# A change to a kernel

A Trainium2 kernel in raw Bass. Each change is traced through the code before it is run; then its result is given, and at the end why.

## The inputs

From the reference program:

~~~python
kernel_name = 'mk_xattn_seq_d2_seqx_r8_a694d0'
~~~

The reference program's inputs, by name, type and shape:

~~~text
x: float32 [16, 256, 128]
ctx_1024: float32 [16, 1601, 128]
mask_BxSxS_ik0: int32 [16, 256, 256]
mask_BxSxS2_if1: int32 [16, 256, 1601]
L0_xattn_sa_wq: float32 [128, 128]
L0_xattn_sa_bq: float32 [128]
L0_xattn_sa_wk: float32 [128, 128]
L0_xattn_sa_bk: float32 [128]
L0_xattn_sa_wv: float32 [128, 128]
L0_xattn_sa_bv: float32 [128]
L0_xattn_sa_wo: float32 [128, 128]
L0_xattn_sa_bo: float32 [128]
L0_xattn_ca_wq: float32 [128, 128]
L0_xattn_ca_bq: float32 [128]
L0_xattn_ca_wk: float32 [128, 128]
L0_xattn_ca_bk: float32 [128]
L0_xattn_ca_wv: float32 [128, 128]
L0_xattn_ca_bv: float32 [128]
L0_xattn_ca_wo: float32 [128, 128]
L0_xattn_ca_bo: float32 [128]
L0_xattn_ln1_g: float32 [128]
L0_xattn_ln1_b: float32 [128]
L0_xattn_ln2_g: float32 [128]
L0_xattn_ln2_b: float32 [128]
L0_xattn_ln3_g: float32 [128]
L0_xattn_ln3_b: float32 [128]
L0_xattn_router_w: float32 [128, 8]
L0_xattn_router_b: float32 [8]
L0_xattn_e_w1: float32 [8, 128, 512]
L0_xattn_e_b1: float32 [8, 512]
L0_xattn_e_w2: float32 [8, 512, 128]
L0_xattn_e_b2: float32 [8, 128]
L1_xattn_norm1_w: float32 [128]
L1_xattn_norm2_w: float32 [128]
L1_xattn_norm3_w: float32 [128]
L1_xattn_sa_wq: float32 [128, 128]
L1_xattn_sa_wk: float32 [128, 128]
L1_xattn_sa_wv: float32 [128, 128]
L1_xattn_sa_wo: float32 [128, 128]
L1_xattn_ca_wq: float32 [128, 128]
L1_xattn_ca_wk: float32 [128, 128]
L1_xattn_ca_wv: float32 [128, 128]
L1_xattn_ca_wo: float32 [128, 128]
L1_xattn_gate_w: float32 [8, 128]
L1_xattn_exp_w1: float32 [8, 512, 128]
L1_xattn_exp_w2: float32 [8, 128, 512]
L1_xattn_sh_w1: float32 [512, 128]
L1_xattn_sh_w2: float32 [128, 512]
~~~

## The kernel

This version passes the check below.

~~~python
from contextlib import ExitStack
import numpy as np
import concourse.bass as bass
from concourse import mybir
F32 = mybir.dt.float32
F32R = mybir.dt.float32r
BF16 = mybir.dt.bfloat16
I32 = mybir.dt.int32
U32 = mybir.dt.uint32
ALU = mybir.AluOpType
ACT = mybir.ActivationFunctionType
AX = mybir.AxisListType.X
B, S, D, SK = 16, 256, 128, 1601
H, HD = 16, 8
P = 128
QT = S // P
HG = 4
NG = H // HG
GR = HG * HD
QROWS = 3 * GR
MROW = QROWS
KROWS = QROWS + 1
VW = HD + 1
VCOLS = H * VW
VPAD = 32 - VW
CHUNK = 402
E0, E1, FF, TOPK = 8, 8, 512, 2
NF = FF // P
EPS = 1e-5
BIG = 2.0 ** 100
SCALE = float(1.0 / np.sqrt(np.float32(HD)))
PAIRS = B // 2
def spans(n, step):
    return [(a, min(step, n - a)) for a in range(0, n, step)]
class Counter:
    def __init__(self, ctx, nc, name, clock, engine, step=1, usual=0.2, latency=0.1):
        self.sem, self.step, self.value = ctx.enter_context(nc.semaphore(name)), step, 0
        self.clock, self.engine, self.usual, self.latency = clock, id(engine), usual, latency
    def after(self, instruction, us=None):
        instruction.then_inc(self.sem, self.step)
        self.value += self.step
        self.clock[self.engine] += self.usual if us is None else us
        return (self, self.value, self.clock[self.engine] + self.latency)
class Ring:
    def __init__(self, buffers):
        self.buffers = buffers
        self.restart()
    def restart(self):
        self.free = [(n, None) for n in range(len(self.buffers))]
    def take(self):
        slot, mark = self.free.pop(0)
        return slot, self.buffers[slot], mark
    def release(self, slot, mark):
        self.free.append((slot, mark))
    def next(self):
        return self.free[0][1] if self.free else None
def at(*marks):
    return max((mark[2] for mark in marks if mark is not None), default=0.0)
def alternate(*streams):
    ready = [0.0] * len(streams)
    live = list(range(len(streams)))
    while live:
        k = min(live, key=lambda n: ready[n])
        try:
            ready[k] = next(streams[k])
        except StopIteration:
            live.remove(k)
            continue
        yield min(ready[n] for n in live)
def chain(*steps):
    for one in steps:
        yield from one
def build(nc, t, out):
    with ExitStack() as ctx:
        program(ctx, nc, t, out)
def program(ctx, nc, t, out):
    pe, dve, act, pool, sp = nc.tensor, nc.vector, nc.scalar, nc.gpsimd, nc.sync
    def sb(name, shape, dtype=F32):
        return ctx.enter_context(nc.sbuf_tensor(name, shape, dtype))
    ident = sb("ident", [P, P])
    ident_b = sb("ident_b", [P, P], BF16)
    head_sel = sb("head_sel", [QROWS, HG])
    iota = sb("iota", [P, E0])
    causal_q = sb("causal_q", [P, QT, S], BF16)
    causal_k = sb("causal_k", [P, QT, S], BF16)
    w_split = sb("w_split", [P, 2, 3, NG, QROWS])
    w_key = sb("w_key", [P, 2, D])
    w_val = sb("w_val", [P, 2, 2, VCOLS])
    w_out = sb("w_out", [P, 2, 2, D])
    b_q = sb("b_q", [QROWS, 2, 3, NG])
    b_k = sb("b_k", [P, 2])
    b_val = sb("b_val", [P, 2, 2, VCOLS])
    rows = sb("rows", [P, 13, D])
    router = sb("router", [P, 2, E0])
    router_b = sb("router_b", [P, E0])
    b_hid = sb("b_hid", [P, E0, NF])
    b_eo = sb("b_eo", [E0, D])
    halves = sb("halves", [P, 2])
    context_in = Ring([sb("ctxT", [P, SK])])
    split_keys = Ring([(sb("k_hi", [P, SK], F32R), sb("k_lo", [P, SK], F32R))])
    mask_words = Ring([sb("mask_words", [P, 7 * S], I32)])
    probs = Ring([sb(f"probs{n}", [P, HG, S]) for n in range(3)])
    hidden = Ring([sb(f"hidden{n}", [P, NF, S]) for n in range(2)])
    q_diag = Ring([sb(f"q_diag{n}", [KROWS, HG, S], F32R) for n in range(3)])
    experts = Ring([sb(f"expert{n}", [P, 2, FF]) for n in range(3)])
    neg_max_row = Ring([sb(f"neg_max_row{n}", [HG, S], F32R) for n in range(3)])
    junk = sb("junk", [P, 512], BF16)
    mask_bias_q, mask_bias_k = sb("mask_bias_q", [P, QT, SK], BF16), sb("mask_bias_k", [P, 13, S], BF16)
    cross_bias = Ring([(mask_bias_q, mask_bias_k)])
    scores = Ring([ctx.enter_context(nc.psum_tensor(f"scores{n}", [P, HG, S], F32)) for n in range(2)])
    small = Ring([ctx.enter_context(nc.psum_tensor(f"small{n}", [P, 512], F32)) for n in range(3)])
    sums = Ring([ctx.enter_context(nc.psum_tensor(f"sums{n}", [P, 512], F32)) for n in range(1)])
    clock = {id(engine): 0.0 for engine in (pe, dve, act, pool, sp)}
    c_pe = Counter(ctx, nc, "c_pe", clock, pe, usual=0.3)
    c_dve = Counter(ctx, nc, "c_dve", clock, dve)
    c_act = Counter(ctx, nc, "c_act", clock, act, usual=0.45)
    c_pool = Counter(ctx, nc, "c_pool", clock, pool, usual=0.5)
    counters = [c_pe, c_dve, c_act, c_pool]
    def dma_counter(name, engine=sp, latency=2.5):
        c = Counter(ctx, nc, name, clock, engine, 16, usual=0.05, latency=latency)
        counters.append(c)
        return c
    c_ctx, c_mask, c_setup = dma_counter("c_ctx", latency=7.0), dma_counter("c_mask", latency=7.0), dma_counter("c_setup")
    c_expert = [dma_counter(f"c_expert{n}", latency=5.0) for n in range(len(experts.buffers))]
    c_maxrow = [dma_counter(f"c_maxrow{n}", act) for n in range(len(q_diag.buffers))]
    reached = {}
    def wait(engine, *marks):
        for mark in marks:
            if mark is None:
                continue
            counter, value, time = mark
            key = (id(engine), id(counter))
            if reached.get(key, 0) < value:
                engine.wait_ge(counter.sem, value)
                reached[key] = value
            clock[id(engine)] = max(clock[id(engine)], time)
    w_loads = [(ident, "ident"), (head_sel, "head_sel"), (iota, "iota"), (w_split, "w_split"), (w_key, "w_key"), (w_val, "w_val"),
               (w_out, "w_out"), (b_q, "b_q"), (b_k, "b_k"), (b_val, "b_val"), (rows, "rows"),
               (router, "router"), (router_b, "router_b"), (b_hid, "b_hid"), (b_eo, "b_eo"), (halves, "halves")]
    for tile, name in w_loads:
        loaded = c_setup.after(sp.dma_start(tile[:], t[name]))
    for n, name in enumerate(("causal_q", "causal_k")):
        loaded = c_setup.after(sp.dma_start(probs.buffers[n][:, 0:QT, :], t[name]))
    wait(dve, loaded)
    c_dve.after(dve.tensor_copy(causal_q[:], probs.buffers[0][:, 0:QT, :]))
    c_dve.after(dve.tensor_copy(causal_k[:], probs.buffers[1][:, 0:QT, :]))
    c_dve.after(dve.tensor_copy(ident_b[:], ident[:]))
    class Stream:
        def __init__(self, n):
            self.n = n
            self.x = sb(f"x{n}", [P, QT, D])
            self.xT = sb(f"xT{n}", [P, S])
            self.q = sb(f"q{n}", [QROWS, NG, S], F32R)
            self.ks = sb(f"ks{n}", [KROWS, NG, S], F32R)
            self.vs = sb(f"vs{n}", [P, QT * VCOLS + VPAD])
            self.kc = sb(f"kc{n}", [KROWS, NG, SK], F32R)
            self.vc = sb(f"vc{n}", [P, 13 * VCOLS + VPAD])
            self.o = sb(f"o{n}", [P, NG, S])
            self.tmp = sb(f"tmp{n}", [P, QT, D])
            self.tmpT = sb(f"tmpT{n}", [P, S])
            self.chunk_max = sb(f"chunk_max{n}", [P, QT * HG, 4])
            self.neg_max = sb(f"neg_max{n}", [P, QT * HG])
            self.stats = sb(f"stats{n}", [P, QT, 6])
            self.mean_var = sb(f"mean_var{n}", [P, QT, 2])
            self.rstd = sb(f"rstd{n}", [P, QT])
            self.rden = sb(f"rden{n}", [P, QT, H])
            self.lg = sb(f"lg{n}", [P, QT, E0])
            self.top = sb(f"top{n}", [P, QT, 8])
            self.idx = sb(f"idx{n}", [P, QT, 8], U32)
            self.idxf = sb(f"idxf{n}", [P, QT, 8])
            self.gate = sb(f"gate{n}", [P, QT, 4])
            self.pick = sb(f"pick{n}", [P, QT, E0])
            self.comb = sb(f"comb{n}", [P, QT, E0 + 1])
            self.mself_q = sb(f"mself_q{n}", [P, QT, S], BF16)
            self.mself_k = sb(f"mself_k{n}", [P, QT, S], BF16)
            self.c_x = dma_counter(f"c_x{n}")
            self.c_kc = dma_counter(f"c_kc{n}", latency=8.0)
            self.c_out = dma_counter(f"c_out{n}")
        def restart(self):
            self.xT_read = self.ks_read = self.vs_read = self.kc_read = self.vc_read = self.q_read = None
            self.neg_max_read = self.o_read = self.tmp_read = self.tmpT_read = self.comb_read = None
            self.x_ready = self.xT_ready = self.comb_ready = self.kc_ready = self.vc_ready = None
            self.mself_ready = self.mcross_ready = self.mself_read = None
            self.group = {}
    streams = [Stream(0), Stream(1)]
    for st in streams:
        c_dve.after(dve.memset(st.ks[MROW:KROWS].bitcast(F32), 1.0))
        c_dve.after(dve.memset(st.kc[MROW:KROWS].bitcast(F32), 1.0))
        c_dve.after(dve.memset(st.vs[:], 0.0))
        c_dve.after(dve.memset(st.vc[:], 0.0))
    def restart():
        nc.all_engine_barrier()
        for c in counters:
            sp.sem_clear(c.sem)
            c.value = 0
        nc.all_engine_barrier()
        reached.clear()
        for ring in (probs, hidden, q_diag, experts, neg_max_row, scores, small, sums, context_in, split_keys,
                     mask_words):
            ring.restart()
        for st in streams:
            st.restart()
        for engine in clock:
            clock[engine] = 0.0
    restart()
    def until_free(ring):
        later = 0.0
        while not ring.free:
            later = max(later, clock[id(pe)]) + 0.5
            yield later
    def transpose_state(st, source, ready):
        yield at(ready, small.next())
        slot, ps, free = small.take()
        wait(pe, ready, free)
        for qt in range(QT):
            last = pe.transpose(ps[:, qt * P:(qt + 1) * P], source[:, qt, :], ident[:])
        st.tmp_read = turned = c_pe.after(last, 0.45)
        wait(act, turned, st.xT_read)
        st.xT_ready = c_act.after(act.activation(st.xT[:], ps[:, 0:S], ACT.Copy), 0.36)
        small.release(slot, st.xT_ready)
    def inverse_root(st, ready):
        wait(pool, ready)
        return c_pool.after(pool.tensor_tensor(st.rstd[:], st.mean_var[:, :, 1], halves[:], ALU.pow))
    def layer_norm(st, ready, gain, bias):
        wait(dve, ready)
        for qt in range(QT):
            done = c_dve.after(dve.bn_stats(st.stats[:, qt, :], st.x[:, qt, :]))
        wait(dve, done)
        for qt in range(QT):
            done = c_dve.after(dve.bn_aggr(st.mean_var[:, qt, :], st.stats[:, qt, :]))
        wait(dve, done)
        done = c_dve.after(dve.tensor_scalar(st.mean_var[:, :, 1], st.mean_var[:, :, 1], EPS, None, ALU.add))
        rooted = inverse_root(st, done)
        yield at(rooted)
        wait(dve, rooted)
        for qt in range(QT):
            done = c_dve.after(dve.tensor_scalar(st.x[:, qt, :], st.x[:, qt, :], st.mean_var[:, qt, 0:1],
                                                 st.rstd[:, qt:qt + 1], ALU.subtract, ALU.mult))
        wait(dve, done)
        done = c_dve.after(dve.tensor_tensor(st.x[:], st.x[:], wide(rows[:, gain, :], QT), ALU.mult))
        wait(dve, done)
        st.x_ready = c_dve.after(dve.tensor_tensor(st.x[:], st.x[:], wide(rows[:, bias, :], QT), ALU.add), 0.3)
    def wide(ap, n):
        return ap.unsqueeze(1).to_broadcast([ap.shape[0], n, ap.shape[1]])
    def rms_norm(st, ready, gain):
        wait(dve, ready, st.tmp_read)
        for qt in range(QT):
            done = c_dve.after(dve.tensor_tensor_reduce(st.tmp[:, qt, :], st.x[:, qt, :], st.x[:, qt, :], 1.0 / D,
                                                        EPS, ALU.mult, ALU.add, st.mean_var[:, qt, 1:2]))
        rooted = inverse_root(st, done)
        yield at(rooted)
        wait(dve, rooted)
        for qt in range(QT):
            done = c_dve.after(dve.scalar_tensor_tensor(
                out=st.tmp[:, qt, :], in0=st.x[:, qt, :], scalar=st.rstd[:, qt:qt + 1], in1=rows[:, gain, :],
                op0=ALU.mult, op1=ALU.mult))
        st.normed = done
    def project_split(st, weight, bias, dest, lo_rows, dest_free):
        slot, ps, free = scores.take()
        wait(pe, st.xT_ready, free)
        for g in range(NG):
            last = pe.matmul(ps[0:QROWS, g, :], weight[:, g, :], st.xT[:], start=True, stop=True)
        st.xT_read = projected = c_pe.after(last, 1.8)
        wait(dve, projected, *dest_free)
        for g in range(NG):
            high = c_dve.after(dve.tensor_scalar(dest[0:QROWS, g, :], ps[0:QROWS, g, :], bias[:, g:g + 1], None,
                                                 ALU.add), 0.33)
        a, b = lo_rows
        wait(dve, high)
        for g in range(NG):
            done = c_dve.after(dve.scalar_tensor_tensor(
                out=dest[a:b, g, :], in0=ps[a:b, g, :], scalar=bias[a:b, g:g + 1],
                in1=dest[a:b, g, :].bitcast(F32), op0=ALU.add, op1=ALU.subtract), 0.33)
        scores.release(slot, done)
        return done
    def self_values(st, layer):
        slot, ps, free = small.take()
        wait(pe, st.xT_ready, free)
        for kt in range(QT):
            last = pe.matmul(ps[:, kt * VCOLS:(kt + 1) * VCOLS], st.xT[:, kt * P:(kt + 1) * P],
                             w_val[:, layer, 0, :], start=True, stop=True)
        st.xT_read = made = c_pe.after(last, 0.5)
        wait(dve, made, st.vs_read)
        n = QT * VCOLS
        done = c_dve.after(dve.tensor_tensor(st.vs[:, 0:n].rearrange("p (k v) -> p k v", k=QT),
                                             ps[:, 0:n].rearrange("p (k v) -> p k v", k=QT),
                                             wide(b_val[:, layer, 0, :], QT), ALU.add), 0.4)
        small.release(slot, done)
        return done
    def maxima(st, g, keys, keys_ready, n_keys, mask, mask_ready):
        yield from until_free(q_diag)
        slot, qd, free = q_diag.take()
        wait(pool, st.q_ready, free)
        for j in range(HG):
            built = c_pool.after(pool.tensor_scalar(qd[0:QROWS, j, :], st.q[:, g, :].bitcast(F32),
                                                    head_sel[:, j:j + 1], 1.0, ALU.mult, ALU.mult), 0.46)
        if g == NG - 1:
            st.q_read = built
        parts = [(min(k0, max(n_keys - CHUNK, 0)), min(CHUNK, n_keys)) for k0, _ in spans(n_keys, CHUNK)]
        for qt in range(QT):
            for j in range(HG):
                for c, (k0, kn) in enumerate(parts):
                    yield at(built, keys_ready, small.next())
                    pslot, ps, pfree = small.take()
                    wait(pe, built, keys_ready, pfree)
                    made = c_pe.after(pe.matmul(ps[:, 0:kn], qd[0:QROWS, j, qt * P:(qt + 1) * P],
                                                keys[0:QROWS, g, k0:k0 + kn], start=True, stop=True), 0.5 * kn / 1000)
                    wait(dve, made, mask_ready, st.neg_max_read)
                    result = st.chunk_max[:, qt * HG + j, c:c + 1]
                    if mask is None:
                        done = dve.tensor_reduce(result, ps[:, 0:kn], AX, ALU.max)
                    else:
                        done = dve.tensor_tensor_reduce(ps[:, 0:kn], ps[:, 0:kn], mask[:, qt, k0:k0 + kn], 1.0,
                                                        -3e38, ALU.add, ALU.max, result)
                    done = c_dve.after(done, 0.08 + kn / 960)
                    small.release(pslot, done)
        wait(dve, done)
        negated = c_dve.after(dve.tensor_reduce(st.neg_max[:], st.chunk_max[:, :, 0:len(parts)], AX, ALU.max,
                                                negate=True))
        yield at(negated, small.next())
        pslot, ps, pfree = small.take()
        wait(pe, negated, pfree)
        for qt in range(QT):
            last = pe.transpose(ps[0:HG, qt * P:(qt + 1) * P], st.neg_max[:, qt * HG:(qt + 1) * HG], ident[:])
        st.neg_max_read = turned = c_pe.after(last)
        rslot, row, rfree = neg_max_row.take()
        wait(act, turned, rfree)
        copied = c_act.after(act.activation(row[:], ps[0:HG, 0:S], ACT.Copy))
        small.release(pslot, copied)
        wait(act, copied)
        placed = c_maxrow[slot].after(act.dma_start(qd[MROW:KROWS, :, :].bitcast(F32), row[:].bitcast(F32)))
        neg_max_row.release(rslot, placed)
        st.group[g] = (slot, qd, placed)
    def exponentials(st, g, keys, n_keys, values, values_ready, mask):
        slot, qd, placed = st.group[g]
        yield from until_free(sums)
        oslot, acc, ofree = sums.take()
        parts = spans(n_keys, P)
        waiting = []
        def weigh():
            kt, kn, pslot, pr, expd = waiting.pop(0)
            wait(pe, expd)
            if kt == 0:
                wait(pe, ofree, values_ready)
            for j in range(HG):
                v0 = kt * VCOLS + (g * HG + j) * VW
                last = pe.matmul(acc[32 * j:32 * j + 32, 0:S], values[0:kn, v0:v0 + 32], pr[0:kn, j, :],
                                 start=kt == 0, stop=kt == len(parts) - 1)
            st.summed = c_pe.after(last, 0.52)
            probs.release(pslot, st.summed)
        for kt, (k0, kn) in enumerate(parts):
            yield at(placed, scores.next())
            sslot, ps, sfree = scores.take()
            wait(pe, placed, sfree)
            for half in range(2):
                pair = slice(2 * half, 2 * half + 2)
                last = pe.matmul(ps[0:kn, pair, :], keys[:, g, k0:k0 + kn], qd[:, pair, :], start=True,
                                 stop=mask is None)
                if mask is not None:
                    last = pe.matmul(ps[0:kn, pair, :], ident_b[0:kn, 0:kn], wide(mask[0:kn, kt, :], 2),
                                     start=False, stop=True)
            st.keys_read = made = c_pe.after(last, 0.44 if mask is None else 0.88)
            pslot, pr, pfree = probs.take()
            wait(act, made, pfree)
            expd = c_act.after(act.activation(pr[0:kn], ps[0:kn], ACT.Exp, scale=SCALE), 0.9)
            scores.release(sslot, expd)
            waiting.append((kt, kn, pslot, pr, expd))
            if len(waiting) > 1:
                yield at(waiting[0][4], ofree, values_ready)
                weigh()
        q_diag.release(slot, st.keys_read)
        yield at(expd, ofree, values_ready)
        weigh()
        wait(act, st.summed, st.o_read)
        st.o_ready = c_act.after(act.activation(st.o[:, g, :], acc[:, 0:S], ACT.Copy))
        sums.release(oslot, st.o_ready)
    def attention(st, layer, cross, keys, keys_ready, n_keys, values, values_ready, mask_q, mask_k, mask_ready,
                  bias_row, residual_ready):
        wait(pool, residual_ready)
        st.x_ready = c_pool.after(pool.tensor_tensor(st.x[:], st.x[:], wide(rows[:, bias_row, :], QT), ALU.add))
        yield from maxima(st, 0, keys, keys_ready, n_keys, mask_q, mask_ready)
        wait(pe, mask_ready)
        for g in range(NG):
            steps = [exponentials(st, g, keys, n_keys, values, values_ready, mask_k)]
            if g + 1 < NG:
                steps.append(maxima(st, g + 1, keys, keys_ready, n_keys, mask_q, mask_ready))
            yield from alternate(*steps)
        st.values_read = st.summed
        for qt in range(QT):
            yield at(st.o_ready, small.next())
            slot, ps, free = small.take()
            wait(pe, st.o_ready, free)
            for g in range(NG):
                last = pe.transpose(ps[:, g * P:(g + 1) * P], st.o[:, g, qt * P:(qt + 1) * P], ident[:])
            st.o_read = turned = c_pe.after(last, 0.9)
            by_head = ps[:].rearrange("p (h c) -> p h c", h=H)
            wait(dve, turned, st.tmp_read)
            inverted = c_dve.after(dve.reciprocal(st.rden[:, qt, :], by_head[:, :, HD]))
            wait(dve, inverted)
            done = c_dve.after(dve.tensor_tensor(
                st.tmp[:, qt, :].rearrange("p (h c) -> p h c", h=H), by_head[:, :, 0:HD],
                st.rden[:, qt, :].unsqueeze(2).to_broadcast([P, H, HD]), ALU.mult))
            small.release(slot, done)
        yield at(done, small.next())
        slot, ps, free = small.take()
        wait(pe, done, free)
        for qt in range(QT):
            last = pe.transpose(ps[:, qt * P:(qt + 1) * P], st.tmp[:, qt, :], ident[:])
        st.tmp_read = turned = c_pe.after(last)
        wait(act, turned, st.tmpT_read)
        copied = c_act.after(act.activation(st.tmpT[:], ps[:, 0:S], ACT.Copy))
        small.release(slot, copied)
        yield at(copied, small.next())
        slot, ps, free = small.take()
        wait(pe, copied, free)
        for qt in range(QT):
            last = pe.matmul(ps[:, qt * D:(qt + 1) * D], st.tmpT[:, qt * P:(qt + 1) * P],
                             w_out[:, layer, int(cross), :], start=True, stop=True)
        st.tmpT_read = made = c_pe.after(last)
        wait(dve, made, st.x_ready)
        st.x_ready = c_dve.after(dve.tensor_tensor(st.x[:].rearrange("p a d -> p (a d)"), ps[:, 0:QT * D],
                                                   st.x[:].rearrange("p a d -> p (a d)"), ALU.add))
        small.release(slot, st.x_ready)
    def self_attention(st, layer, mask_q, mask_k, mask_ready, bias_row, residual_ready):
        yield at(st.xT_ready, scores.next())
        k_done = project_split(st, w_split[:, layer, 1], b_q[:, layer, 1, :], st.ks, (GR, 2 * GR), [st.ks_read])
        yield at(scores.next())
        st.q_ready = project_split(st, w_split[:, layer, 0], b_q[:, layer, 0, :], st.q, (2 * GR, 3 * GR),
                                   [st.q_read])
        v_done = self_values(st, layer)
        yield from attention(st, layer, False, st.ks, k_done, S, st.vs, v_done, mask_q, mask_k, mask_ready,
                             bias_row, residual_ready)
        st.ks_read = st.keys_read
        st.vs_read = st.values_read
    def cross_attention(st, layer, mask_q, mask_k, mask_ready, bias_row, residual_ready):
        yield at(st.xT_ready, scores.next())
        st.q_ready = project_split(st, w_split[:, layer, 2], b_q[:, layer, 2, :], st.q, (2 * GR, 3 * GR),
                                   [st.q_read])
        yield from attention(st, layer, True, st.kc, st.kc_ready, SK, st.vc, st.vc_ready, mask_q, mask_k,
                             mask_ready, bias_row, residual_ready)
        st.kc_read = st.keys_read
        st.vc_read = st.values_read
    def context(st, layer, batch):
        yield from until_free(context_in)
        cslot, ctxT, cfree = context_in.take()
        wait(sp, cfree)
        loaded = c_ctx.after(sp.dma_start(ctxT[:], t["ctxT"][bass.ds(batch, 1)].rearrange("a p n -> (a p) n")))
        yield from until_free(split_keys)
        kslot, (k_hi, k_lo), kfree = split_keys.take()
        for k0, kn in spans(SK, CHUNK):
            yield at(loaded, kfree, small.next())
            slot, ps, free = small.take()
            wait(pe, loaded, free)
            made = c_pe.after(pe.matmul(ps[:, 0:kn], w_key[:, layer, :], ctxT[:, k0:k0 + kn], start=True,
                                        stop=True), 0.75)
            wait(dve, made, kfree)
            high = c_dve.after(dve.tensor_scalar(k_hi[:, k0:k0 + kn], ps[:, 0:kn], b_k[:, layer:layer + 1], None,
                                                 ALU.add), 0.5)
            wait(dve, high)
            low = c_dve.after(dve.scalar_tensor_tensor(
                out=k_lo[:, k0:k0 + kn], in0=ps[:, 0:kn], scalar=b_k[:, layer:layer + 1],
                in1=k_hi[:, k0:k0 + kn].bitcast(F32), op0=ALU.add, op1=ALU.subtract), 0.55)
            small.release(slot, low)
        wait(sp, low, st.kc_read)
        for g in range(NG):
            for part, source in enumerate((k_hi, k_lo, k_hi)):
                st.kc_ready = st.c_kc.after(sp.dma_start(st.kc[part * GR:(part + 1) * GR, g, :].bitcast(F32),
                                                         source[g * GR:(g + 1) * GR, :].bitcast(F32)))
        split_keys.release(kslot, st.kc_ready)
        tiles = spans(SK, P)
        for first in range(0, len(tiles), 3):
            some = tiles[first:first + 3]
            kn = some[0][1]
            yield at(loaded, small.next())
            slot, ps, free = small.take()
            wait(pe, loaded, free)
            for n, (k0, _) in enumerate(some):
                last = pe.matmul(ps[0:kn, n * VCOLS:(n + 1) * VCOLS], ctxT[:, k0:k0 + kn], w_val[:, layer, 1, :],
                                 start=True, stop=True)
            made = c_pe.after(last, 0.8)
            wait(dve, made, st.vc_read)
            w = len(some)
            st.vc_ready = c_dve.after(dve.tensor_tensor(
                st.vc[0:kn, first * VCOLS:(first + w) * VCOLS].rearrange("p (k v) -> p k v", k=w),
                ps[0:kn, 0:w * VCOLS].rearrange("p (k v) -> p k v", k=w),
                wide(b_val[0:kn, layer, 1, :], w), ALU.add), 0.55)
            small.release(slot, st.vc_ready)
        context_in.release(cslot, made)
    def mask_bias(st, source, dest, dest_free):
        k, n = dest.shape[0], dest.shape[1] * dest.shape[2]
        yield from until_free(mask_words)
        slot, words, free = mask_words.take()
        view = words[0:k, 0:n].rearrange("p (a b) -> p a b", a=dest.shape[1])
        wait(sp, free)
        loaded = c_mask.after(sp.dma_start(view, source))
        yield at(loaded)
        wait(dve, loaded, dest_free)
        done = c_dve.after(dve.tensor_scalar(dest, view, 0, -BIG, ALU.is_equal, ALU.mult), 1.0)
        mask_words.release(slot, done)
        st.masked = done
    def masks(st, batch):
        b = bass.ds(batch, 1)
        yield from mask_bias(st, t["mself"][b].rearrange("a (q p) k -> (a p) q k", p=P), st.mself_q[:],
                  st.mself_read)
        yield from mask_bias(st, t["mselfT"][b].rearrange("a (q p) k -> (a p) q k", p=P), st.mself_k[:],
                                   None)
        st.mself_ready = st.masked
        yield from until_free(cross_bias)
        _, _, masks_read = cross_bias.take()
        for qt in range(QT):
            yield at(masks_read)
            yield from mask_bias(st, t["mcross"][b, qt * P:(qt + 1) * P, :].rearrange("a p k -> p a k"),
                      mask_bias_q[:, qt:qt + 1, :], masks_read)
        full = SK // P
        for k0, kn in ((0, 6), (6, full - 6)):
            yield from mask_bias(st, t["mcrossT"][b, k0 * P:(k0 + kn) * P, :].rearrange("a (q p) k -> (a p) q k", p=P),
                      mask_bias_k[:, k0:k0 + kn, :], None)
        yield from mask_bias(st, t["mcrossT"][b, full * P:SK, :].rearrange("a p k -> p a k"),
                                    mask_bias_k[0:SK - full * P, full:full + 1, :], None)
        st.mcross_ready = st.masked
    def route(st, layer, ready):
        yield at(st.xT_ready, small.next())
        slot, ps, free = small.take()
        wait(pe, st.xT_ready, free)
        for qt in range(QT):
            last = pe.matmul(ps[:, qt * E0:(qt + 1) * E0], st.xT[:, qt * P:(qt + 1) * P], router[:, layer, :],
                             start=True, stop=True)
        made = c_pe.after(last)
        wait(dve, made)
        logits = ps[:, 0:QT * E0].rearrange("p (q e) -> p q e", q=QT)
        if layer == 0:
            done = c_dve.after(dve.tensor_tensor(st.lg[:], logits, wide(router_b[:], QT), ALU.add))
        else:
            done = c_dve.after(dve.tensor_copy(st.lg[:], logits))
        small.release(slot, done)
        if layer == 0:
            wait(dve, done)
            done = c_dve.after(dve.tensor_reduce(st.gate[:, :, 0], st.lg[:], AX, ALU.max))
            wait(dve, done)
            done = c_dve.after(dve.tensor_tensor(st.lg[:], st.lg[:],
                                                 st.gate[:, :, 0:1].to_broadcast([P, QT, E0]), ALU.subtract))
            wait(act, done)
            done = c_act.after(act.activation(st.lg[:], st.lg[:], ACT.Exp))
            yield at(done)
            wait(dve, done)
            done = c_dve.after(dve.tensor_reduce(st.gate[:, :, 0], st.lg[:], AX, ALU.add))
            wait(dve, done)
            done = c_dve.after(dve.reciprocal(st.gate[:, :, 1], st.gate[:, :, 0]))
            wait(dve, done)
            done = c_dve.after(dve.tensor_tensor(st.lg[:], st.lg[:],
                                                 st.gate[:, :, 1:2].to_broadcast([P, QT, E0]), ALU.mult))
        wait(dve, done)
        for qt in range(QT):
            done = c_dve.after(dve.max(st.top[:, qt, :], st.lg[:, qt, :]))
        wait(dve, done)
        for qt in range(QT):
            done = c_dve.after(dve.max_index(st.idx[:, qt, :], st.top[:, qt, :], st.lg[:, qt, :]))
        found = done
        done = c_dve.after(dve.tensor_tensor(st.gate[:, :, 2], st.top[:, :, 1], st.top[:, :, 0], ALU.subtract))
        wait(act, done)
        done = c_act.after(act.activation(st.gate[:, :, 2], st.gate[:, :, 2], ACT.Exp))
        wait(dve, found)
        turned = c_dve.after(dve.tensor_copy(st.idxf[:], st.idx[:]))
        yield at(done)
        wait(dve, done)
        done = c_dve.after(dve.tensor_scalar(st.gate[:, :, 3], st.gate[:, :, 2], 1.0, None, ALU.add))
        wait(dve, done)
        done = c_dve.after(dve.reciprocal(st.gate[:, :, 0], st.gate[:, :, 3]))
        wait(dve, done)
        if layer == 1:
            done = c_dve.after(dve.tensor_scalar(st.gate[:, :, 0], st.gate[:, :, 0], 0.5, None, ALU.mult))
            wait(dve, done)
        done = c_dve.after(dve.tensor_tensor(st.gate[:, :, 1], st.gate[:, :, 0], st.gate[:, :, 2], ALU.mult))
        wait(dve, done, turned, st.comb_read)
        for qt in range(QT):
            done = c_dve.after(dve.tensor_scalar(st.pick[:, qt, :], iota[:], st.idxf[:, qt, 0:1],
                                                 st.gate[:, qt, 0:1], ALU.is_equal, ALU.mult))
            done = c_dve.after(dve.tensor_scalar(st.comb[:, qt, 0:E0], iota[:], st.idxf[:, qt, 1:2],
                                                 st.gate[:, qt, 1:2], ALU.is_equal, ALU.mult))
        wait(dve, done)
        st.comb_ready = c_dve.after(dve.tensor_tensor(st.comb[:, :, 0:E0], st.comb[:, :, 0:E0], st.pick[:],
                                                      ALU.add))
    def experts_of(st, layer, residual_ready):
        count = E0 if layer == 0 else E1 + 1
        if layer == 0:
            yield at(st.comb_ready, small.next())
            slot, ps, free = small.take()
            wait(pe, st.comb_ready, free)
            for qt in range(QT):
                last = pe.transpose(ps[0:E0, qt * P:(qt + 1) * P], st.comb[:, qt, 0:E0], ident[:])
            st.comb_read = turned = c_pe.after(last)
            wait(act, turned, st.tmpT_read)
            copied = c_act.after(act.activation(st.tmpT[0:E0, :], ps[0:E0, 0:S], ACT.Copy))
            small.release(slot, copied)
            yield at(copied, small.next())
            slot, ps, free = small.take()
            wait(pe, copied, free)
            for qt in range(QT):
                last = pe.matmul(ps[:, qt * D:(qt + 1) * D], st.tmpT[0:E0, qt * P:(qt + 1) * P], b_eo[:],
                                 start=True, stop=True)
            st.tmpT_read = made = c_pe.after(last)
            wait(dve, made, residual_ready)
            flat = st.x[:].rearrange("p a d -> p (a d)")
            residual_ready = c_dve.after(dve.tensor_tensor(flat, ps[:, 0:QT * D], flat, ALU.add))
            small.release(slot, residual_ready)
        loads = []
        def load():
            eslot, weights, wfree = experts.take()
            wait(sp, wfree)
            loads.append((eslot, weights, c_expert[eslot].after(sp.dma_start(
                weights[:].rearrange("p a n -> p (a n)"), t["experts"][layer * E0 + load.e]))))
            load.e += 1
        load.e = 0
        def first(e):
            eslot, weights, loaded = loads.pop(0)
            slot, ps, free = scores.take()
            wait(pe, loaded, st.xT_ready, free)
            for f in range(NF):
                last = pe.matmul(ps[:, f, :], weights[:, 0, f * P:(f + 1) * P], st.xT[:], start=True, stop=True)
            st.xT_read = made = c_pe.after(last, 1.75)
            hslot, hid, hfree = hidden.take()
            wait(act, made, hfree)
            if layer == 0:
                for f in range(NF):
                    ready = c_act.after(act.activation(hid[:, f, :], ps[:, f, :], ACT.Gelu,
                                                       bias=b_hid[:, e, f:f + 1]), 0.36)
            else:
                ready = c_act.after(act.activation(hid[:], ps[:], ACT.Tanh, scale=0.5), 0.9)
                wait(dve, ready)
                ready = c_dve.after(dve.scalar_tensor_tensor(
                    out=hid[:].rearrange("p a b -> p (a b)"), in0=hid[:].rearrange("p a b -> p (a b)"), scalar=1.0,
                    in1=ps[:].rearrange("p a b -> p (a b)"), op0=ALU.add, op1=ALU.mult), 1.3)
            scores.release(slot, ready)
            return e, eslot, weights, hslot, hid, ready
        def second(e, eslot, weights, hslot, hid, ready):
            slot, ps, free = small.take()
            wait(pe, ready, free)
            for qt in range(QT):
                for f in range(NF):
                    last = pe.matmul(ps[:, qt * D:(qt + 1) * D], hid[:, f, qt * P:(qt + 1) * P],
                                     weights[:, 1, f * D:(f + 1) * D], start=f == 0, stop=f == NF - 1)
            made = c_pe.after(last, 1.8)
            hidden.release(hslot, made)
            experts.release(eslot, made)
            wait(dve, made, st.x_ready, residual_ready, st.comb_ready)
            for qt in range(QT):
                st.x_ready = c_dve.after(dve.scalar_tensor_tensor(
                    out=st.x[:, qt, :], in0=ps[:, qt * D:(qt + 1) * D], scalar=st.comb[:, qt, e:e + 1],
                    in1=st.x[:, qt, :], op0=ALU.mult, op1=ALU.add))
            small.release(slot, st.x_ready)
        before = None
        for e in range(count):
            if not loads:
                if before is not None:
                    yield at(before[-1], small.next())
                    second(*before)
                    before = None
                yield from until_free(experts)
                load()
            if load.e < count and experts.free:
                load()
            if not hidden.free and before is not None:
                yield at(before[-1], small.next())
                second(*before)
                before = None
            yield from until_free(hidden)
            yield at(loads[0][2], st.xT_ready, scores.next())
            if not hidden.free:
                yield from until_free(hidden)
            begun = first(e)
            if before is not None:
                yield at(before[-1], small.next())
                second(*before)
            before = begun
        yield at(before[-1], small.next())
        second(*before)
        st.comb_read = st.x_ready
    def first_layer(st, batch, prepare_context):
        b = bass.ds(batch, 1)
        loaded = st.c_x.after(sp.dma_start(st.x[:], t["x"][b].rearrange("a (q p) d -> (a p) q d", p=P)))
        yield from transpose_state(st, st.x, loaded)
        steps = [self_attention(st, 0, causal_q, causal_k, None, 0, st.xT_ready)]
        if prepare_context:
            steps.append(context(st, 0, batch))
        yield from alternate(*steps)
        yield from layer_norm(st, st.x_ready, 4, 5)
        yield from transpose_state(st, st.x, st.x_ready)
        yield from cross_attention(st, 0, None, None, None, 1, st.xT_ready)
        yield from layer_norm(st, st.x_ready, 6, 7)
        yield from transpose_state(st, st.x, st.x_ready)
        yield from route(st, 0, st.x_ready)
        yield from alternate(experts_of(st, 0, st.x_ready), context(st, 1, batch), masks(st, batch))
    def second_layer(st, batch, next_batch):
        yield from layer_norm(st, st.x_ready, 8, 9)
        yield from rms_norm(st, st.x_ready, 10)
        yield from transpose_state(st, st.tmp, st.normed)
        yield from self_attention(st, 1, st.mself_q, st.mself_k, st.mself_ready, 2, st.normed)
        yield from rms_norm(st, st.x_ready, 11)
        yield from transpose_state(st, st.tmp, st.normed)
        yield from cross_attention(st, 1, mask_bias_q, mask_bias_k, st.mcross_ready, 3, st.normed)
        cross_bias.release(0, st.keys_read)
        yield from rms_norm(st, st.x_ready, 12)
        yield from transpose_state(st, st.tmp, st.normed)
        yield from route(st, 1, st.normed)
        wait(dve, st.comb_read)
        st.comb_ready = c_dve.after(dve.memset(st.comb[:, :, E1:E1 + 1], 0.5))
        steps = [experts_of(st, 1, st.x_ready)]
        if next_batch is not None:
            steps.append(context(st, 0, next_batch))
        yield from alternate(*steps)
        yield at(st.x_ready)
        wait(sp, st.x_ready)
        stored = st.c_out.after(sp.dma_start(
            out[bass.ds(batch, 1)].rearrange("a (q p) d -> (a p) q d", p=P), st.x[:]))
        wait(sp, stored)
    def issue(*steps):
        for _ in alternate(*steps):
            pass
    odd, even = streams
    issue(first_layer(even, 0, True), context(odd, 0, 1))
    restart()
    with nc.Fori(0, PAIRS - 1) as i:
        issue(chain(first_layer(odd, i * 2 + 1, False), second_layer(odd, i * 2 + 1, i * 2 + 3)),
              chain(second_layer(even, i * 2, i * 2 + 2), first_layer(even, i * 2 + 2, False)))
        restart()
    issue(chain(first_layer(odd, B - 1, False), second_layer(odd, B - 1, None)), second_layer(even, B - 2, None))
def kernel(**inputs):
    import concourse.bacc as bacc
    from concourse.bass_utils import run_bass_kernel_spmd
    a = {k: np.asarray(v) for k, v in inputs.items()}
    f32 = np.float32
    def layer(n):
        return lambda name: a[f"L{n}_xattn_{name}"]
    l0, l1 = layer(0), layer(1)
    zero = np.zeros(D, f32)
    def values(w):
        padded = np.zeros((D, H, VW), f32)
        padded[:, :, :HD] = w.reshape(D, H, HD)
        return padded.reshape(D, VCOLS)
    def value_bias(b):
        padded = np.ones((H, VW), f32)
        padded[:, :HD] = b.reshape(H, HD)
        return np.broadcast_to(padded.reshape(1, VCOLS), (P, VCOLS))
    def thrice(w):
        return np.repeat(w.reshape(D, NG, 1, GR), 3, axis=2).reshape(D, NG, QROWS)
    def row_bias(b):
        return np.tile(b.reshape(NG, GR).T, (3, 1))
    tri = np.tril(np.ones((S, S), bool))
    causal = np.where(tri, f32(0), f32(-BIG)).astype(f32)
    def tiles(m):
        return m.reshape(QT, P, S).transpose(1, 0, 2)
    def expert(w1, w2):
        return np.concatenate([w1, w2.reshape(NF, P, D).transpose(1, 0, 2).reshape(P, NF * D)], axis=1)
    w1s = [l0("e_w1")[e] for e in range(E0)] + [l1("exp_w1")[e].T for e in range(E1)] + [l1("sh_w1").T]
    w2s = [l0("e_w2")[e] for e in range(E0)] + [l1("exp_w2")[e].T for e in range(E1)] + [l1("sh_w2").T]
    arrays = {
        "x": a["x"],
        "ctxT": a["ctx_1024"].transpose(0, 2, 1),
        "mself": a["mask_BxSxS_ik0"],
        "mselfT": a["mask_BxSxS_ik0"].transpose(0, 2, 1),
        "mcross": a["mask_BxSxS2_if1"],
        "mcrossT": a["mask_BxSxS2_if1"].transpose(0, 2, 1),
        "ident": np.eye(P, dtype=f32),
        "head_sel": np.tile(np.kron(np.eye(HG, dtype=f32), np.ones((HD, 1), f32)), (3, 1)),
        "iota": np.broadcast_to(np.arange(E0, dtype=f32), (P, E0)),
        "causal_q": tiles(causal),
        "causal_k": tiles(causal.T),
        "w_split": np.stack([
            np.stack([thrice(l0("sa_wq")), thrice(l0("sa_wk")), thrice(l0("ca_wq"))]),
            np.stack([thrice(l1("sa_wq").T), thrice(l1("sa_wk").T), thrice(l1("ca_wq").T)]),
        ]).transpose(2, 0, 1, 3, 4),
        "w_key": np.stack([l0("ca_wk"), l1("ca_wk").T], axis=1),
        "w_val": np.stack([np.stack([values(l0("sa_wv")), values(l0("ca_wv"))]),
                           np.stack([values(l1("sa_wv").T), values(l1("ca_wv").T)])]).transpose(2, 0, 1, 3),
        "w_out": np.stack([np.stack([l0("sa_wo"), l0("ca_wo")]),
                           np.stack([l1("sa_wo").T, l1("ca_wo").T])]).transpose(2, 0, 1, 3),
        "b_q": np.stack([np.stack([row_bias(l0("sa_bq")), row_bias(l0("sa_bk")), row_bias(l0("ca_bq"))]),
                         np.stack([row_bias(zero)] * 3)]).transpose(2, 0, 1, 3),
        "b_k": np.stack([l0("ca_bk"), zero], axis=1),
        "b_val": np.stack([np.stack([value_bias(l0("sa_bv")), value_bias(l0("ca_bv"))]),
                           np.stack([value_bias(zero)] * 2)]).transpose(2, 0, 1, 3),
        "rows": np.broadcast_to(np.stack([
            l0("sa_bo"), l0("ca_bo"), zero, zero, l0("ln1_g"), l0("ln1_b"), l0("ln2_g"), l0("ln2_b"), l0("ln3_g"),
            l0("ln3_b"), l1("norm1_w"), l1("norm2_w"), l1("norm3_w")]), (P, 13, D)),
        "router": np.stack([l0("router_w"), l1("gate_w").T], axis=1),
        "router_b": np.broadcast_to(l0("router_b"), (P, E0)),
        "b_hid": l0("e_b1").reshape(E0, NF, P).transpose(2, 0, 1),
        "b_eo": l0("e_b2"),
        "halves": np.full((P, 2), -0.5, f32),
        "experts": np.stack([expert(w1, w2) for w1, w2 in zip(w1s, w2s)]),
    }
    arrays = {k: np.ascontiguousarray(v) for k, v in arrays.items()}
    nc = bacc.Bacc("TRN2", target_bir_lowering=False, num_devices=1, dynamic_dma_scratch_size=1024)
    t = {k: nc.dram_tensor(f"in_{k}", v.shape, mybir.dt.from_np(v.dtype), kind="ExternalInput").ap()
         for k, v in arrays.items()}
    out = nc.dram_tensor("out_x", (B, S, D), F32, kind="ExternalOutput").ap()
    build(nc, t, out)
    r = run_bass_kernel_spmd(nc, [{f"in_{k}": v for k, v in arrays.items()}], core_ids=[0])
    return r.results[0]["out_x"]
~~~

## The check

Each version is built for the chip and then run in the instruction-level simulator with its race detector on. The run must end, and the outputs must be finite and agree with the reference within bounds. A version can fail by a data race, a semaphore race, a deadlock, NaN or inf, wrong values, a read of memory that it has not written, or a refusal by the build. The simulator fills memory that was never written with NaN and refuses most reads of bytes that still belong to an earlier tile.

## Change 1, to the kernel above

~~~diff
--- before.py
+++ after.py
@@ -137,8 +137,8 @@
     w_loads = [(ident, "ident"), (head_sel, "head_sel"), (iota, "iota"), (w_split, "w_split"), (w_key, "w_key"), (w_val, "w_val"),
                (w_out, "w_out"), (b_q, "b_q"), (b_k, "b_k"), (b_val, "b_val"), (rows, "rows"),
                (router, "router"), (router_b, "router_b"), (b_hid, "b_hid"), (b_eo, "b_eo"), (halves, "halves")]
-    for tile, name in w_loads:
-        loaded = c_setup.after(sp.dma_start(tile[:], t[name]))
+    for n, (tile, name) in enumerate(w_loads):
+        loaded = c_setup.after((sp, act)[n % 2].dma_start(tile[:], t[name]))
     for n, name in enumerate(("causal_q", "causal_k")):
         loaded = c_setup.after(sp.dma_start(probs.buffers[n][:, 0:QT, :], t[name]))
     wait(dve, loaded)
@@ -185,9 +185,9 @@
     streams = [Stream(0), Stream(1)]
     for st in streams:
         c_dve.after(dve.memset(st.ks[MROW:KROWS].bitcast(F32), 1.0))
-        c_dve.after(dve.memset(st.kc[MROW:KROWS].bitcast(F32), 1.0))
-        c_dve.after(dve.memset(st.vs[:], 0.0))
-        c_dve.after(dve.memset(st.vc[:], 0.0))
+        c_pool.after(pool.memset(st.kc[MROW:KROWS].bitcast(F32), 1.0))
+        c_dve.after(dve.memset(st.vs[:, QT * VCOLS:], 0.0))
+        c_dve.after(dve.memset(st.vc[:, 12 * VCOLS:], 0.0))
     def restart():
         nc.all_engine_barrier()
         for c in counters:
@@ -290,6 +290,7 @@
     def maxima(st, g, keys, keys_ready, n_keys, mask, mask_ready):
         yield from until_free(q_diag)
         slot, qd, free = q_diag.take()
+        yield at(st.q_ready, free)
         wait(pool, st.q_ready, free)
         for j in range(HG):
             built = c_pool.after(pool.tensor_scalar(qd[0:QROWS, j, :], st.q[:, g, :].bitcast(F32),
@@ -690,11 +691,12 @@
         yield from transpose_state(st, st.x, st.x_ready)
         yield from route(st, 0, st.x_ready)
         yield from alternate(experts_of(st, 0, st.x_ready), context(st, 1, batch), masks(st, batch))
-    def second_layer(st, batch, next_batch):
+    def second_self(st):
         yield from layer_norm(st, st.x_ready, 8, 9)
         yield from rms_norm(st, st.x_ready, 10)
         yield from transpose_state(st, st.tmp, st.normed)
         yield from self_attention(st, 1, st.mself_q, st.mself_k, st.mself_ready, 2, st.normed)
+    def second_cross(st, batch, next_batch):
         yield from rms_norm(st, st.x_ready, 11)
         yield from transpose_state(st, st.tmp, st.normed)
         yield from cross_attention(st, 1, mask_bias_q, mask_bias_k, st.mcross_ready, 3, st.normed)
@@ -717,13 +719,14 @@
         for _ in alternate(*steps):
             pass
     odd, even = streams
-    issue(first_layer(even, 0, True), context(odd, 0, 1))
+    issue(chain(first_layer(even, 0, True), second_self(even)), context(odd, 0, 1))
     restart()
     with nc.Fori(0, PAIRS - 1) as i:
-        issue(chain(first_layer(odd, i * 2 + 1, False), second_layer(odd, i * 2 + 1, i * 2 + 3)),
-              chain(second_layer(even, i * 2, i * 2 + 2), first_layer(even, i * 2 + 2, False)))
+        issue(chain(first_layer(odd, i * 2 + 1, False), second_self(odd), second_cross(odd, i * 2 + 1, i * 2 + 3)),
+              chain(second_cross(even, i * 2, i * 2 + 2), first_layer(even, i * 2 + 2, False), second_self(even)))
         restart()
-    issue(chain(first_layer(odd, B - 1, False), second_layer(odd, B - 1, None)), second_layer(even, B - 2, None))
+    issue(chain(first_layer(odd, B - 1, False), second_self(odd), second_cross(odd, B - 1, None)),
+          second_cross(even, B - 2, None))
 def kernel(**inputs):
     import concourse.bacc as bacc
     from concourse.bass_utils import run_bass_kernel_spmd
~~~

### Trace

1. The diff, hunk by hunk.
 - Setup loads: 16 `w_loads` DMAs alternate between `sp` and `act`. All still increment `c_setup`.
 - Memsets: row 96 of each `kc` moves to `pool` with `c_pool`. `vs` is zeroed only from column `QT * VCOLS`, and `vc` only from column `12 * VCOLS`.
 - `maxima`: one added `yield at(st.q_ready, free)` between the take of a `q_diag` slot and the Pool wait.
 - `second_layer` is split into `second_self` and `second_cross`.
 - `issue` calls: even's `second_self` moves in front of `restart()`, in the prologue and at the end of the loop body. For even, the tail runs only `second_cross(even, B - 2, None)`.

2. `c_setup`. There are 16 loads and 2 causal loads, 18 in all, so the last mark is 18*16 = 288. The only wait is `wait(dve, loaded)` at 288. Could another set of increments meet it? The Trainium skill's DMA page warns that with several DMAs in flight on one semaphore, an intermediate value does not tell which have landed. Here 288 is the total of everything ever added, so it needs all 18, whichever queue each used. The last `loaded` comes from the causal loop and carries 288. DVE passes it before joining `nc.all_engine_barrier()`, and SP's `sem_clear` follows that barrier. The ACT increments are therefore ordered before the clear. Closed.

3. Destinations of the ACT loads. They are distinct SBUF tiles, plain fp32 to fp32 copies with no cast, which is legal on the ACT queue. No engine reads them before DVE's wait except through the barrier, and `ident` is copied after the wait.

4. `pool.memset(st.kc[MROW:KROWS].bitcast(F32), 1.0)`. This is SBUF, partition 96, 4*1601 = 6404 fp32 elements, legal for GpSimd. Who else writes row 96 of `kc`? The context DMAs write `part * GR:(part + 1) * GR`, rows 0 to 95. The first reader is PE in `exponentials`, after `restart()`. No named wait takes the Pool mark, so the order rests on the barrier. The DVE memset of `ks` row 96 uses the same barrier. Is the Pool increment ordered with the clear of `c_pool`? The clear stands between two all-engine barriers that Pool joins. Whether a barrier waits for completed engine work is not printed. The printed code needs it for every engine whose last instruction is unwaited, and here only Pool's share is new.

5. `vs`. VCOLS = 16*9 = 144, the width is 288+23 = 311, and the memset covers 288..310. `self_values` writes columns 0..287 on all 128 partitions before each self attention. The widest read is kt=1, g=3, j=3: v0 = 144+135 = 279, columns 279..310. For kt=0, head 15, it is 135..166, inside the written part. `values_ready` is waited at kt 0. Every byte has a writer.

6. `vc`. The width is 13*144+23 = 1895, and the memset covers 1728..1894 on 128 partitions. `spans(1601, 128)` gives 12 tiles of 128 and one of 65. Groups start at 0, 3, 6 and 9 with kn=128 and write columns 0..1727 on all partitions. The group at 12 writes 1728..1871 on rows 0..64. Critical read: kt=11, head 15, v0 = 1584+135 = 1719, columns 1719..1750 on 128 rows. Rows 65..127 of columns 1728 and up hold the memset's zeros. The last read, kt=12 head 15, takes 1863..1894 on 65 rows, memset beyond 1871. A middle read, kt=2 head 15, crosses into tile 3 at column 432, written by the second group; `vc_ready` is the mark of the last group on the same DVE counter. The partial memset is exactly enough.

7. The extra yield in `maxima`. The slot is now held while another generator runs. Can `until_free` spin for ever? Two streams may want 4 slots and have 3. A slot is released in `exponentials`, which needs `sums`; the `sums` holder takes `scores` and `probs` and needs no further `q_diag`. A holder suspended at the new yield resumes when its time is least, since spinning generators raise their own time by 0.5 past the PE clock. `st.q_ready` was set by `project_split` and `free` is a captured mark, so both stay valid. Every emitted wait still names an increment emitted earlier, so no cycle can form among engines. `probs` holds at most 2 across a yield, under the single `sums` slot.

8. Marks across the moved `restart()`. After it, `second_cross(even)` starts with `rms_norm(st, st.x_ready, 11)`. `x_ready`, `tmp_read`, `xT_read`, `q_read` and `comb_read` are None, and the work behind them lies before the barrier. `st.normed` is not reset, but `rms_norm` rewrites it before its first use. `keys_read` and `summed` are rewritten by the cross attention before `cross_bias.release(0, st.keys_read)`.

9. `cross_bias`, which `restart()` does not reset. Prologue: even's `masks` takes the slot, leaving it empty at restart. Loop: even's `second_cross` releases it, odd's `masks` takes it, odd's `second_cross` releases it, even's `masks` takes it, and `second_self` follows. It is empty again, so no stale mark crosses a clear. Tail: even releases, odd takes and releases. No circular wait: even's `second_cross` needs nothing from odd's masks.

10. `mself_q` and `mself_k`, written with `mself_read` None. Even now writes them in `first_layer` and reads them in `second_self` in the same segment, with `mself_ready` waited on DVE and by `wait(pe, mask_ready)`. The next write is after a barrier. Odd does the same. This is tighter than the old order.

11. `kc` DMAs. Could even's `context(st, 1, batch)` still be writing when the new early cross attention reads with `kc_ready` None? In the old order self attention followed the restart; now it precedes it. The 12 DMAs are issued before `alternate` of the first layer ends, and the whole of `second_self` runs between them and the barrier. In the prologue no printed line waits on the last of them before `sem_clear`. That gap existed before and now has more work in front of the clear, but the page on DMA gives order only by the semaphore. How the barrier treats DMAs is not printed. `second_self` touches `ks` and `vs`, not `kc` or `vc`.

12. Batch indices. Prologue: even batch 0 through self. i=0: odd 1, cross of 0, then even 2. i=3: odd 7, cross of 6, even 8. i=6: odd 13, cross of 12, even 14. Tail: odd 15 and cross of 14. Each of the 16 batches gets one first layer, one self and one cross. `next_batch` reaches 15 at i=6. `second_layer` has no remaining caller.

13. Weighing. No certain fault was found. The riskiest new access is the kt=11 read of `vc` columns 1728..1750 on rows 65..127, closed by `dve.memset(st.vc[:, 12 * VCOLS:], 0.0)`. What remains is the unwaited `kc` DMA before the clear, which the change moves further from the barrier, and two queues feeding `c_setup`, covered by the wait for the full 288. The forecast is a pass.

Verdict before the run: it passes the check (chance of passing: 88 in 100).

### Result

The version passed the check.

## Why change 1 passed

A near version read memory that it had not written, or went out of bounds:

~~~text
RuntimeError: Attempt to read data for sbuf tensor vc1 (id: 77) accessed memory that's partially uninitialized
~~~

From that version to this one:

~~~diff
--- before.py
+++ after.py
@@ -188,5 +188,5 @@
         c_pool.after(pool.memset(st.kc[MROW:KROWS].bitcast(F32), 1.0))
         c_dve.after(dve.memset(st.vs[:, QT * VCOLS:], 0.0))
-        c_dve.after(dve.memset(st.vc[:, 13 * VCOLS:], 0.0))
+        c_dve.after(dve.memset(st.vc[:, 12 * VCOLS:], 0.0))
     def restart():
         nc.all_engine_barrier()
~~~

The narrowed memset is the place most easily broken. In `exponentials` each value operand is `values[0:kn, v0:v0 + 32]`, 32 columns for a head that owns 9, so the last heads of a tile read into the next tile. For kt=11, head 15, v0 = 11*144 + 135 = 1719, and the read takes columns 1719 to 1750 on 128 rows. Heads 13 and 14 cross column 1728 too. The context code writes tile 12 through `st.vc[0:kn, ...]` with kn = 65, so rows 65 to 127 from column 1728 on have only the memset as writer.

`dve.memset(st.vc[:, 12 * VCOLS:], 0.0)` starts at 1728 and covers them, with the padding 1872 to 1894. The near version started at `13 * VCOLS` = 1872, which left columns 1728 to 1871 of those rows unwritten. Its message, `vc1` "partially uninitialized", fits this. `vc1` is the even stream's tile, the first stream to run cross attention. The message names no instruction, so the kt=11 matmul is the likely reader.

The rule that every byte these matmuls read must have been written comes from the check. `vs` needs only its tail, since both its tiles fill all 128 rows.

The trace in hindsight. The forecast was right. Step 6 decided it, and step 13 named the same access and line. Recounted: 18 loads give 288; `vs` ends at 310 and `vc` at 1894; the kt=11 read is 1719 to 1750; the loop makes 7 trips. Steps 4 and 11 rest on how `nc.all_engine_barrier()` treats finished engine work and DMAs, which is not printed; step 7 argues the build-time schedule without running it. The pass settles, for the simulator, the Pool memset ordered by the barrier, the `kc` DMAs before `sem_clear`, the two queues on `c_setup`, and the added yield while a `q_diag` slot is held. It does not settle these for the chip.

To carry over. When a clearing memset is narrowed to a tail, list the widest read of each tile against the rows and columns the later writes fill, above all where the last tile is partial in rows and the previous tile's padded read runs into it.
